# A change to a kernel

A Trainium2 kernel in Tile for eight cores. Each change is traced through the code before it is run; then its result is given, and at the end why.

## The inputs

From the reference program:

~~~python
kernel_name = 'mk_recurrent_d1_jaxref_r8_4da4af'
~~~

The reference program's inputs, by name, type and shape, before any split over the cores:

~~~text
L0_attn_x: bfloat16 [8, 512, 128]
L0_attn_Wkqv: bfloat16 [4, 128, 384]
L0_attn_Wm1: bfloat16 [4, 128, 256]
L0_attn_bm1: bfloat16 [4, 256]
L0_attn_Wm2: bfloat16 [4, 128, 128]
L0_attn_bm2: bfloat16 [4, 128]
L0_attn_gn_g: bfloat16 [4, 128]
L0_attn_gn_b: bfloat16 [4, 128]
L0_attn_Wf1: bfloat16 [4, 128, 256]
L0_attn_bf1: bfloat16 [4, 256]
L0_attn_Wf2: bfloat16 [4, 256, 128]
L0_attn_bf2: bfloat16 [4, 128]
L0_attn_ln_g: bfloat16 [4, 128]
L0_attn_ln_b: bfloat16 [4, 128]
L0_ffn_gate_w: bfloat16 [128, 8]
L0_ffn_w1: bfloat16 [8, 128, 512]
L0_ffn_b1: bfloat16 [8, 512]
L0_ffn_w2: bfloat16 [8, 512, 128]
L0_ffn_b2: bfloat16 [8, 128]
~~~

## The kernel

This version passes the check below.

~~~python
import numpy as np
import ml_dtypes
import concourse.bass as bass
import concourse.tile as tile
from concourse import mybir
from contextlib import ExitStack, contextmanager
BF = mybir.dt.bfloat16
FH = mybir.dt.float16
F32 = mybir.dt.float32
AF = mybir.ActivationFunctionType
OP = mybir.AluOpType
AX = mybir.AxisListType
L, S, D, NT, E = 4, 512, 128, 4, 8
ZS = 1.0 / 256.0
PS = 1.0 / 256.0
def input_shard_spec():
    return {"L0_attn_x": (("core_a", "core_b", "hbm"), None, None)}
def kernel(tc: tile.TileContext, ins: dict, outs: list) -> None:
    nc = tc.nc
    out = outs[0]
    V, A, P, T = nc.vector, nc.scalar, nc.gpsimd, nc.tensor
    eye = np.eye(128, dtype=np.float32)
    one = np.ones((128, 128), np.float32)
    tok = np.arange(512, dtype=np.float32).reshape(4, 128).T
    rn_np = (1.0 + np.sqrt(tok)) * np.sqrt(128.0) * ZS
    desc_np = np.tile(np.arange(8, 0, -1, dtype=np.float32)[None, :], (128, 4))
    cf_np = np.concatenate([rn_np, np.full((128, 4), -0.5), np.full((128, 4), 1e-5), desc_np], 1).astype(np.float32)
    blob = np.concatenate(
        [
            eye.astype(ml_dtypes.bfloat16).view(np.uint16),
            eye.astype(np.float16).view(np.uint16),
            (np.triu(one) * ZS).astype(np.float16).view(np.uint16),
            np.ascontiguousarray(cf_np).view(np.uint16),
        ],
        1,
    )
    c_d = nc.inline_tensor(np.ascontiguousarray(blob).view(np.float32), name="c_d")
    EPSM = float(1e-5 * PS * PS)
    with ExitStack() as es:
        cp = es.enter_context(tc.sbuf_pool(name="const", bufs=1))
        wk = es.enter_context(tc.sbuf_pool(name="work", bufs=2))
        sm = es.enter_context(tc.sbuf_pool(name="small", bufs=4))
        dr = es.enter_context(tc.tile_pool(name="dr", bufs=1, space=bass.MemoryType.DRAM))
        ps = es.enter_context(tc.psum_pool(name="ps", bufs=6))
        pm = es.enter_context(tc.psum_pool(name="pm", bufs=2))
        def pst(shape, dt=F32, name="c"):
            return ps.tile(shape, dt, tag="c", name=name)
        def pmt(shape, dt=F32, name="m"):
            return pm.tile(shape, dt, tag="m", name=name)
        X = cp.tile([128, 4, 128], BF, name="X")
        x_d = ins["L0_attn_x"][0]
        nc.sync.dma_start(out=X[:], in_=x_d.rearrange("(t p) d -> p t d", p=128))
        cst = cp.tile([128, blob.shape[1] // 2], F32, name="cst")
        nc.sync.dma_start(out=cst[:], in_=c_d[:])
        wkqv = [cp.tile([128, n, 384], BF, name=f"wkqv{n}") for n in (1, L - 1)]
        wm1 = [cp.tile([128, n, 256], BF, name=f"wm1{n}") for n in (1, L - 1)]
        wkqv_d = ins["L0_attn_Wkqv"].rearrange("l d f -> d l f")
        wm1_d = ins["L0_attn_Wm1"].rearrange("l d f -> d l f")
        nc.sync.dma_start(out=wkqv[0][:], in_=wkqv_d[:, 0:1, :])
        nc.sync.dma_start(out=wm1[0][:], in_=wm1_d[:, 0:1, :])
        gw = cp.tile([128, 8], BF, name="gw")
        nc.sync.dma_start(out=gw[:], in_=ins["L0_ffn_gate_w"][:, :])
        XP = cp.tile([128, 4, 128], BF, name="XP")
        nc.sync.dma_start(out=XP[:], in_=x_d.rearrange("(p k) d -> p k d", k=4))
        bm1r = cp.tile([1, L, 256], BF, name="bm1r")
        nc.sync.dma_start(out=bm1r[:], in_=ins["L0_attn_bm1"][:, :].unsqueeze(0))
        bm2r = cp.tile([1, L, 128], BF, name="bm2r")
        nc.sync.dma_start(out=bm2r[:], in_=ins["L0_attn_bm2"][:, :].unsqueeze(0))
        bf1r = cp.tile([1, L, 256], BF, name="bf1r")
        nc.sync.dma_start(out=bf1r[:], in_=ins["L0_attn_bf1"][:, :].unsqueeze(0))
        wm2 = cp.tile([128, L, 128], BF, name="wm2")
        nc.sync.dma_start(out=wm2[:], in_=ins["L0_attn_Wm2"].rearrange("l d f -> d l f"))
        wf1 = cp.tile([128, L, 256], BF, name="wf1")
        nc.sync.dma_start(out=wf1[:], in_=ins["L0_attn_Wf1"].rearrange("l d f -> d l f"))
        wf2 = cp.tile([128, L, 2, 128], BF, name="wf2")
        nc.sync.dma_start(out=wf2[:], in_=ins["L0_attn_Wf2"].rearrange("l (h p) d -> p l h d", p=128))
        lgB = cp.tile([128, L, 128], BF, name="lgB")
        nc.sync.dma_start(out=lgB[:], in_=ins["L0_attn_ln_g"][:, :].partition_broadcast(128))
        lbB = cp.tile([128, L, 128], BF, name="lbB")
        nc.sync.dma_start(out=lbB[:], in_=ins["L0_attn_ln_b"][:, :].partition_broadcast(128))
        nc.sync.dma_start(out=wkqv[1][:], in_=wkqv_d[:, 1:L, :])
        nc.sync.dma_start(out=wm1[1][:], in_=wm1_d[:, 1:L, :])
        w1 = cp.tile([128, E, 128, 4], BF, name="w1")
        nc.sync.dma_start(out=w1[:].rearrange("p e f c -> p e (f c)"), in_=ins["L0_ffn_w1"].rearrange("e d f -> d e f"))
        w2 = cp.tile([128, E, 4, 128], BF, name="w2")
        b1r = cp.tile([8, 128, 4], BF, name="b1r")
        b2r = cp.tile([8, 128], BF, name="b2r")
        R = cp.tile([128, 128], BF, name="R")
        ENG = [e.engine for e in (V, A, P, T)]
        @contextmanager
        def after_here(engs=None):
            with ExitStack() as st:
                seen = set()
                for i in reversed(list(nc.cur_bb.bb.instructions)):
                    if i.engine in (engs or ENG) and i.engine not in seen:
                        seen.add(i.engine)
                        st.enter_context(tc.issue_after(i))
                yield
        identb = cst[:, 0:64].bitcast(BF)
        ident, upper = cst[:, 64:128].bitcast(FH), cst[:, 128:192].bitcast(FH)
        cf = cst[:, 192:236]
        rn, nhalf, epst = cf[:, 0:4], cf[:, 4:8], cf[:, 8:12]
        desc = cf[:, 12:44].rearrange("p (t e) -> p t e", e=8)
        onesb = cp.tile([128, 128], BF, name="onesb")
        invN = cp.tile([128, 128], BF, name="invN")
        inv128 = cp.tile([128, 128], BF, name="inv128")
        cent = cp.tile([128, 128], FH, name="cent")
        ones1_t = cp.tile([1, 256], FH, name="ones1")
        epsc_t = cp.tile([1, 1], FH, name="epsc")
        ones1, epsc = ones1_t[:], epsc_t[:]
        V.memset(epsc, float(np.sqrt(128 * 1e-5)))
        warm = cp.tile([1, 1], FH, name="warm")
        A.activation(out=warm[:], in_=epsc, func=AF.Gelu)
        V.memset(ones1, 1.0)
        V.memset(onesb[:], 1.0)
        V.memset(invN[:], 1.0 / 65536.0)
        V.memset(inv128[:], 1.0 / 128.0)
        rows, NR = {}, 0
        for nm in ["L0_attn_gn_g", "L0_attn_gn_b", "L0_attn_bf2", "L0_attn_ln_g", "L0_attn_ln_b", "L0_attn_bm2"]:
            P.dma_start(out=R[NR : NR + 4, :], in_=ins[nm][:, :])
            rows[nm] = NR
            NR += 4
        def rsqrt(dst, src, n):
            P.tensor_tensor(out=dst, in0=src, in1=nhalf[:, 0:n], op=OP.pow)
        def stats(x, name, ts):
            m = cp.tile([128, len(ts), 2], F32, name=f"mv{name}")
            for k, t in enumerate(ts):
                st = sm.tile([128, 6], F32, name="st0")
                V.bn_stats(out=st[:], in_=x[:, t, :])
                V.bn_aggr(out=m[:, k, :], in_=st[:])
            v = sm.tile([128, 4], F32, name="ve0")[:, 0 : len(ts)]
            V.tensor_tensor(out=v, in0=m[:, :, 1], in1=epst[:, 0 : len(ts)], op=OP.add)
            r = cp.tile([128, len(ts)], F32, name=f"rstd{name}")
            rsqrt(r[:], v, len(ts))
            return m, r
        def new_h(first=False):
            h = wk.tile([128, 4, 132], FH, name="htok")
            (V if first else P).memset(h[:, :, 128:129], 1.0)
            return h
        htok = new_h(True)
        xnT = cp.tile([128, 512], FH, name="xnT")
        for hf in range(2):
            mv0, rstd0 = stats(X, f"a{hf}", (2 * hf, 2 * hf + 1))
            tp = pst([128, 2, 128], FH, "tp")
            for k in range(2):
                t = 2 * hf + k
                V.tensor_scalar(out=htok[:, t, 0:128], in0=X[:, t, :], scalar1=mv0[:, k, 0:1], scalar2=rstd0[:, k : k + 1], op0=OP.subtract, op1=OP.mult)
                T.transpose(tp[:, k, :], htok[:, t, 0:128], ident)
            A.activation(out=xnT[:, hf * 256 : hf * 256 + 256], in_=tp[:].rearrange("p t d -> p (t d)"), func=AF.Copy)
        PT = cp.tile([128, 32], F32, name="PT")
        def params():
            pt_ps = pmt([128, 64], BF, "pt_ps")
            T.transpose(pt_ps[:, 0:NR], R[0:NR, :], identb[0:NR, 0:NR])
            V.tensor_copy(out=PT[:, 0:NR], in_=pt_ps[:, 0:NR])
            V.tensor_scalar(out=cent[:], in0=ident, scalar1=-1.0 / 128.0, scalar2=None, op0=OP.add)
        def par(nm, i):
            return PT[:, rows[nm] + i : rows[nm] + i + 1]
        AT, W1f, W2h, Wbar, Wf2c, bfr, gbb, b2c = [], [], [], [], [], [], [], []
        def prep_a(l):
            tpw = pmt([128, 3, 128], BF, "tpw")
            for i in range(3):
                T.transpose(tpw[:, i, :], wkqv[l > 0][:, max(l - 1, 0), i * 128 : (i + 1) * 128], identb)
            wT = wk.tile([128, 3, 128], BF, name="wT")
            A.activation(out=wT[:], in_=tpw[:], func=AF.Copy)
            fold = pmt([128, 384], F32, "fold")
            T.matmul(fold[:, 0:128], lhsT=wT[:, 1, :], rhs=wT[:, 0, :], start=True, stop=True)
            T.matmul(fold[:, 128:384], lhsT=wT[:, 2, :], rhs=wm1[l > 0][:, max(l - 1, 0), :], start=True, stop=True)
            fw = cp.tile([128, 384], FH, name=f"fw{l}")
            A.activation(out=fw[:], in_=fold[:], func=AF.Copy)
            AT.append(fw[:, 0:128])
            W1f.append(fw[:, 128:384])
        def prep_b(l):
            h2 = cp.tile([128, 128], BF, name=f"w2h{l}")
            ws = sm.tile([128, 1], F32, name="ws")
            V.tensor_scalar(out=h2[:], in0=wm2[:, l, :], scalar1=0.5, scalar2=0.0, op0=OP.mult, op1=OP.add, accum_out=ws[:])
            W2h.append(h2)
            wb = cp.tile([128, 128], BF, name=f"wb{l}")
            V.tensor_scalar(out=wb[:], in0=invN[:], scalar1=ws[:], scalar2=None, op0=OP.mult)
            Wbar.append(wb)
            rs = sm.tile([128, 2], F32, name="rs")
            V.tensor_reduce(out=rs[:], in_=wf2[:, l, :, :], axis=AX.X, op=OP.add)
            V.tensor_scalar(out=rs[:], in0=rs[:], scalar1=1.0 / 128, scalar2=None, op0=OP.mult)
            wc = cp.tile([128, 2, 128], FH, name=f"wf2c{l}")
            for h in range(2):
                V.tensor_scalar(out=wc[:, h, :], in0=wf2[:, l, h, :], scalar1=rs[:, h : h + 1], scalar2=None, op0=OP.subtract)
            Wf2c.append(wc)
            cc = cp.tile([128, 2], BF, name=f"b2c{l}")
            V.tensor_copy(out=cc[:, 0:1], in_=par("L0_attn_bf2", l))
            V.tensor_scalar(out=cc[:, 1:2], in0=par("L0_attn_bm2", l), scalar1=PS, scalar2=None, op0=OP.mult)
            b2c.append(cc)
            bp = pmt([1, 256], F32, "bp")
            T.matmul(bp[:], lhsT=cc[:, 0:1], rhs=wf1[:, l, :], start=True, stop=True)
            br = cp.tile([1, 256], FH, name=f"bfr{l}")
            V.tensor_tensor(out=br[:], in0=bf1r[:, l, :], in1=bp[:], op=OP.subtract)
            bfr.append(br)
            g = cp.tile([128, 1], F32, name=f"gbb{l}")
            V.tensor_tensor(out=g[:], in0=par("L0_attn_gn_b", l), in1=par("L0_attn_bf2", l), op=OP.add)
            gbb.append(g)
        b2s = cp.tile([1, L, 128], BF, name="b2s")
        prep_a(0)
        fin = {}
        pieces = {}
        def hook(l, h):
            for f, off in pieces.get((l, h), ()):
                with after_here(), tc.high_priority(offset=off):
                    f()
        def evac(eng, dst, src):
            if eng is A:
                A.activation(out=dst, in_=src, func=AF.Copy)
            else:
                V.tensor_copy(out=dst, in_=src)
        def layer(l, hT, htok):
            last = l == L - 1
            HS = [slice(0, 256), slice(256, 512)]
            qT = wk.tile([128, 512], FH, name="qT")
            for hf in range(2):
                qp = pst([128, 256], F32, "qp")
                T.matmul(qp[:], lhsT=AT[l], rhs=hT[:, HS[hf]], start=True, stop=True)
                evac(A if hf == 0 else V, qT[:, HS[hf]], qp[:])
            hook(l, 0)
            Hp = pst([128, 3, 129], F32, "Hp")
            Hs = wk.tile([128, 3, 132], FH, name="Hs")
            for c in range(3):
                for t in range(c + 1):
                    T.matmul(Hp[:, c, :], lhsT=htok[:, t, 0:128], rhs=htok[:, t, 0:129], start=(t == 0), stop=(t == c))
            A.activation(out=Hs[:, :, 0:129], in_=Hp[:], func=AF.Copy, scale=ZS)
            sT = wk.tile([128, 4, 128], FH, name="sT")
            for hf in range(2):
                sp = pst([128, 2, 128], F32, "sp")
                for k in range(2):
                    t = 2 * hf + k
                    sl = slice(t * 128, (t + 1) * 128)
                    T.matmul(sp[:, k, :], lhsT=hT[:, sl], rhs=qT[:, sl], start=True, stop=True)
                V.tensor_tensor(out=sT[:, 2 * hf : 2 * hf + 2, :], in0=sp[:], in1=upper.unsqueeze(1).to_broadcast([128, 2, 128]), op=OP.mult)
            hook(l, 1)
            zs = wk.tile([128, 4, 128], FH, name="zs")
            rT = wk.tile([128, 512], FH, name="rT")
            for hf in range(2):
                tq = pst([128, 2], F32, "tq")
                zp = pst([128, 2, 128], F32, "zp")
                for dst, c0, c1 in ((tq, 128, 129), (zp, 0, 128)):
                    for k in range(2):
                        t = 2 * hf + k
                        sl = slice(t * 128, (t + 1) * 128)
                        o = dst[:, k, :] if dst is zp else dst[:, k : k + 1]
                        if t:
                            T.matmul(o, lhsT=qT[:, sl], rhs=Hs[:, t - 1, c0:c1], start=True, stop=False)
                        T.matmul(o, lhsT=sT[:, t, :], rhs=htok[:, t, c0:c1], start=(t == 0), stop=True)
                c1_ = sm.tile([128, 2], F32, name="c1")
                V.tensor_tensor(out=c1_[:], in0=tq[:], in1=rn[:, 2 * hf : 2 * hf + 2], op=OP.max)
                cc = sm.tile([128, 2], F32, name="cc")
                V.scalar_tensor_tensor(out=cc[:], in0=tq[:], scalar=-1.0, in1=c1_[:], op0=OP.mult, op1=OP.max)
                rc = sm.tile([128, 2], F32, name="rc")
                V.reciprocal(out=rc[:], in_=cc[:])
                evac(A, zs[:, 2 * hf : 2 * hf + 2, :], zp[:])
                rp = pst([128, 2, 128], F32, "rp")
                for k in range(2):
                    t = 2 * hf + k
                    dg = wk.tile([128, 128], FH, name="dg", bufs=4)
                    V.tensor_scalar(out=dg[:], in0=ident, scalar1=rc[:, k : k + 1], scalar2=None, op0=OP.mult)
                    T.matmul(rp[:, k, :], lhsT=zs[:, t, :], rhs=dg[:], start=True, stop=True)
                evac(A if hf == 0 else V, rT[:, HS[hf]], rp[:].rearrange("p k i -> p (k i)"))
                hook(l, 2 + hf)
            hb = wk.tile([128, 512], FH, name="hb")
            for hf in range(2):
                V.tensor_scalar(out=hb[:, HS[hf]], in0=hT[:, HS[hf]], scalar1=gbb[l][:], scalar2=None, op0=OP.add)
            pp = wk.tile([128, 512], FH, name="pp")
            pacc = sm.tile([128, 2], F32, name="pacc")
            pab = sm.tile([128, 2], BF, name="pab")
            ea = sm.tile([128, 2], F32, name="ea")
            eab = sm.tile([128, 2], BF, name="eab")
            mps = []
            mm = pst([128, 2], F32, "mm")
            for hf in range(2):
                ap_ = pst([128, 256], F32, "ap_")
                gp = pst([128, 256], F32, "gp")
                g2 = pst([128, 256], F32, "g2")
                for dst, h in ((ap_, 0), (gp, 1), (g2, 1)):
                    T.matmul(dst[:], lhsT=bm1r[:, l, h * 128 : h * 128 + 128], rhs=ones1, start=True, stop=False)
                for dst, h in ((ap_, 0), (gp, 1), (g2, 1)):
                    T.matmul(dst[:], lhsT=W1f[l][:, h * 128 : h * 128 + 128], rhs=rT[:, HS[hf]], start=False, stop=True)
                ab = wk.tile([128, 256], FH, name="ab")
                A.activation(out=ab[:], in_=ap_[:], func=AF.Copy, scale=PS)
                th = wk.tile([128, 256], FH, name="th")
                A.activation(out=th[:], in_=gp[:], func=AF.Tanh, scale=0.5)
                w = wk.tile([128, 256], FH, name="w")
                V.tensor_tensor(out=w[:], in0=g2[:], in1=ab[:], op=OP.mult)
                V.scalar_tensor_tensor(out=pp[:, HS[hf]], in0=th[:], scalar=1.0, in1=w[:], op0=OP.add, op1=OP.mult, accum_out=pacc[:, hf : hf + 1])
            hook(l, 4)
            for hf in range(2):
                mp = pst([128, 256], F32, "mp")
                T.matmul(mp[:], lhsT=b2s[:, l, :], rhs=ones1, start=True, stop=False)
                T.matmul(mp[:], lhsT=W2h[l][:], rhs=pp[:, HS[hf]], start=False, stop=True)
                mps.append(mp)
                sq = wk.tile([128, 256], BF, name="sq")
                A.activation(out=sq[:], in_=mp[:], func=AF.Square, accum_out=ea[:, hf : hf + 1])
            V.tensor_copy(out=pab[:], in_=pacc[:])
            T.matmul(mm[:, 0:1], lhsT=inv128[:], rhs=b2c[l][:, 1:2], start=True, stop=False)
            for hf in range(2):
                T.matmul(mm[:, 0:1], lhsT=Wbar[l][:], rhs=pab[:, hf : hf + 1], start=False, stop=(hf == 1))
            ms = sm.tile([128, 2], F32, name="ms")
            V.tensor_copy(out=ms[:, 0:1], in_=mm[:, 0:1])
            V.tensor_scalar(out=ms[:, 1:2], in0=ms[:, 0:1], scalar1=ms[:, 0:1], scalar2=EPSM, op0=OP.mult, op1=OP.subtract)
            V.tensor_copy(out=eab[:], in_=ea[:])
            m2 = pst([128, 1], F32, "m2")
            for hf in range(2):
                T.matmul(m2[:], lhsT=invN[:], rhs=eab[:, hf : hf + 1], start=(hf == 0), stop=(hf == 1))
            vv = sm.tile([128, 1], F32, name="vv")
            V.tensor_scalar(out=vv[:], in0=m2[:], scalar1=ms[:, 1:2], scalar2=None, op0=OP.subtract)
            rr = sm.tile([128, 1], F32, name="rr")
            rsqrt(rr[:], vv[:], 1)
            hook(l, 5)
            y = wk.tile([128, 512], FH, name="y")
            us = []
            for hf in range(2):
                u = wk.tile([128, 256], F32, name="u")
                V.tensor_scalar(out=u[:], in0=mps[hf][:], scalar1=ms[:, 0:1], scalar2=par("L0_attn_gn_g", l), op0=OP.subtract, op1=OP.mult)
                us.append(u)
            gl = [wk.tile([128, 512], FH, name=f"gl{h}") for h in range(2)]
            for hf in range(2):
                V.scalar_tensor_tensor(out=y[:, HS[hf]], in0=us[hf][:], scalar=rr[:], in1=hb[:, HS[hf]], op0=OP.mult, op1=OP.add)
            for hf in range(2):
                for h in range(2):
                    fp = pst([128, 256], F32, "fp")
                    T.matmul(fp[:], lhsT=bfr[l][:, h * 128 : (h + 1) * 128], rhs=ones1, start=True, stop=False)
                    T.matmul(fp[:], lhsT=wf1[:, l, h * 128 : (h + 1) * 128], rhs=y[:, HS[hf]], start=False, stop=True)
                    A.activation(out=gl[h][:, HS[hf]], in_=fp[:], func=AF.Gelu)
            hook(l, 6)
            nh = new_h() if not last else None
            hTn = wk.tile([128, 512], FH, name="hT") if not last else None
            dps = []
            for hf in range(2):
                dp = pst([128, 2, 129], F32, "dp")
                for k in range(2):
                    t = 2 * hf + k
                    sl = slice(t, 512, 4) if last else slice(t * 128, (t + 1) * 128)
                    if hf == 1:
                        T.matmul(dp[:, k, 128:129], lhsT=ones1[:, 0:128], rhs=epsc, start=True, stop=True)
                    T.matmul(dp[:, k, 0:128], lhsT=y[:, sl], rhs=cent[:], start=True, stop=False)
                    T.matmul(dp[:, k, 0:128], lhsT=gl[0][:, sl], rhs=Wf2c[l][:, 0, :], start=False, stop=False)
                    T.matmul(dp[:, k, 0:128], lhsT=gl[1][:, sl], rhs=Wf2c[l][:, 1, :], start=False, stop=True)
                dps.append(dp)
            hook(l, 7)
            for hf in range(2):
                dp = dps[hf]
                ve = sm.tile([128, 2], F32, name="ve")
                if hf == 0:
                    m4 = sm.tile([128, 2, 2], F32, name="m4")
                    for k in range(2):
                        s6 = sm.tile([128, 6], F32, name="s6")
                        V.bn_stats(out=s6[:], in_=dp[:, k, 0:128])
                        V.bn_aggr(out=m4[:, k, :], in_=s6[:])
                    V.tensor_scalar(out=ve[:], in0=m4[:, :, 1], scalar1=1e-5, scalar2=None, op0=OP.add)
                else:
                    for k in range(2):
                        sq = wk.tile([128, 129], BF, name="sq2")
                        A.activation(out=sq[:], in_=dp[:, k, :], func=AF.Square, scale=float(1.0 / np.sqrt(128.0)), accum_out=ve[:, k : k + 1])
                rs = sm.tile([128, 2], F32, name="rsd")
                rsqrt(rs[:], ve[:], 2)
                hs2 = slice(2 * hf, 2 * hf + 2)
                if not last:
                    xg = wk.tile([128, 2, 128], FH, name="xg")
                    V.tensor_tensor(out=xg[:], in0=dp[:, :, 0:128], in1=rs[:].unsqueeze(2).to_broadcast([128, 2, 128]), op=OP.mult)
                    tp = pst([128, 2, 128], FH, "tp")
                    for k in range(2):
                        T.transpose(tp[:, k, :], xg[:, k, :], ident)
                    tf = tp[:].rearrange("p t d -> p (t d)")
                    lg, lb = par("L0_attn_ln_g", l), par("L0_attn_ln_b", l)
                    if hf == 0:
                        A.activation(out=hTn[:, HS[hf]], in_=tf, func=AF.Identity, bias=lb, scale=lg)
                    else:
                        V.tensor_scalar(out=hTn[:, HS[hf]], in0=tf, scalar1=lg, scalar2=lb, op0=OP.mult, op1=OP.add)
                    xq = wk.tile([128, 2, 128], FH, name="xq")
                    V.tensor_tensor(out=xq[:], in0=xg[:], in1=lgB[:, l, :].unsqueeze(1).to_broadcast([128, 2, 128]), op=OP.mult)
                    P.tensor_tensor(out=nh[:, hs2, 0:128], in0=xq[:], in1=lbB[:, l, :].unsqueeze(1).to_broadcast([128, 2, 128]), op=OP.add)
                else:
                    xo = wk.tile([128, 2, 128], F32, name="xo")
                    for k in range(2):
                        V.scalar_tensor_tensor(out=xo[:, k, :], in0=dp[:, k, 0:128], scalar=rs[:, k : k + 1], in1=fin["G1"][:, 2 * hf + k, :], op0=OP.mult, op1=OP.mult)
                    V.tensor_tensor(out=fin["mine"][hf][:], in0=xo[:], in1=fin["X1"][:, hs2, :], op=OP.add)
            return hTn, nh
        xnP = cp.tile([128, 512], FH, name="xnP")
        def route():
            xp = pmt([128, 4, 128], BF, "xp")
            for t in range(4):
                T.transpose(xp[:, t, :], XP[:, t, :], identb)
            xT = cp.tile([128, 512], BF, name="xT")
            A.activation(out=xT[:], in_=xp[:].rearrange("p t d -> p (t d)"), func=AF.Copy)
            lp = pmt([128, 5, 8], F32, "lp")
            for t in range(4):
                T.matmul(lp[:, t, :], lhsT=xT[:, t * 128 : (t + 1) * 128], rhs=gw[:], start=True, stop=True)
            T.matmul(lp[:, 4, :], lhsT=onesb[:], rhs=gw[:], start=True, stop=True)
            mvp, rstdp = stats(XP, "p", (0, 1, 2, 3))
            A.activation(out=xnP[:].rearrange("d (k p) -> d k p", k=4), in_=xnT[:].rearrange("d (p k) -> d k p", k=4), func=AF.Copy)
            gsum = sm.tile([128, 8], F32, name="gsum")
            V.tensor_copy(out=gsum[:], in_=lp[:, 4, :])
            nm = sm.tile([128, 4], F32, name="nm")
            V.tensor_scalar(out=nm[:], in0=mvp[:, :, 0], scalar1=-1.0, scalar2=None, op0=OP.mult)
            lg = cp.tile([128, 4, 8], F32, name="lg")
            for t in range(4):
                V.scalar_tensor_tensor(out=lg[:, t, :], in0=gsum[:], scalar=nm[:, t : t + 1], in1=lp[:, t, :], op0=OP.mult, op1=OP.add)
            lm = sm.tile([128, 4], F32, name="lm")
            V.tensor_reduce(out=lm[:], in_=lg[:], axis=AX.X, op=OP.max)
            dd = cp.tile([128, 4, 8], F32, name="dd")
            V.tensor_tensor(out=dd[:], in0=lg[:], in1=lm[:].unsqueeze(2).to_broadcast([128, 4, 8]), op=OP.subtract)
            m8 = cp.tile([128, 4, 8], F32, name="m8")
            V.scalar_tensor_tensor(out=m8[:], in0=dd[:], scalar=0.0, in1=desc, op0=OP.is_ge, op1=OP.mult)
            fm = sm.tile([128, 4], F32, name="fm")
            V.tensor_reduce(out=fm[:], in_=m8[:], axis=AX.X, op=OP.max)
            sel = cp.tile([128, 4, 8], F32, name="sel")
            V.tensor_tensor(out=sel[:], in0=m8[:], in1=fm[:].unsqueeze(2).to_broadcast([128, 4, 8]), op=OP.is_equal)
            selb = cp.tile([128, 8, 4], BF, name="selb")
            V.tensor_copy(out=selb[:].rearrange("p e t -> p t e"), in_=sel[:])
            sp_ = pmt([32, 128], BF, "sp_")
            T.transpose(sp_[:], selb[:].rearrange("p e t -> p (e t)"), identb)
            sT32 = cp.tile([32, 128], BF, name="sT32")
            V.tensor_copy(out=sT32[:], in_=sp_[:])
            sd = dr.tile([8, 512], BF, name="sd")
            P.dma_start(out=sd[:, :].rearrange("e (t p) -> (e t) p", p=128), in_=sT32[:])
            selB = cp.tile([128, 8, 512], BF, name="selB")
            P.dma_start(out=selB[:], in_=sd[:, :].partition_broadcast(128))
            sel8 = cp.tile([8, 512], BF, name="sel8")
            P.dma_start(out=sel8[:], in_=sd[:, :])
            P.dma_start(out=b1r[:].rearrange("e f c -> e (f c)"), in_=ins["L0_ffn_b1"][:, :])
            P.dma_start(out=b2r[:], in_=ins["L0_ffn_b2"][:, :])
            P.dma_start(out=w2[:].rearrange("p e c d -> p e (c d)"), in_=ins["L0_ffn_w2"].rearrange("e (p c) d -> p e (c d)", p=128))
            V.tensor_tensor(out=dd[:], in0=dd[:], in1=rstdp[:].unsqueeze(2).to_broadcast([128, 4, 8]), op=OP.mult)
            te = cp.tile([128, 4, 8], F32, name="te")
            A.activation(out=te[:], in_=dd[:], func=AF.Tanh, scale=0.5)
            dn = cp.tile([128, 4, 8], F32, name="dn")
            V.tensor_scalar(out=dn[:], in0=te[:], scalar1=-1.0, scalar2=1.0, op0=OP.mult, op1=OP.add)
            V.reciprocal(out=dn[:], in_=dn[:])
            V.scalar_tensor_tensor(out=dn[:], in0=te[:], scalar=1.0, in1=dn[:], op0=OP.add, op1=OP.mult)
            cw = cp.tile([128, 4], F32, name="cw")
            V.tensor_reduce(out=cw[:], in_=dn[:], axis=AX.X, op=OP.add)
            V.reciprocal(out=cw[:], in_=cw[:])
            hcw = cp.tile([128, 4], F32, name="hcw")
            V.tensor_scalar(out=hcw[:], in0=cw[:], scalar1=0.5, scalar2=None, op0=OP.mult)
            fin.update(sel=sel, selB=selB, sel8=sel8, hcw=hcw)
        xm = cp.tile([128, 8, 512], FH, name="xm")
        hm = cp.tile([128, 4, 512], FH, name="hm")
        yacc = cp.tile([128, 4, 128], F32, name="yacc")
        ff = cp.tile([128, 4, 128], F32, name="ff")
        gg = cp.tile([128, 4, 128], F32, name="gg")
        G1 = cp.tile([128, 4, 128], F32, name="G1")
        X1 = cp.tile([128, 4, 128], F32, name="X1")
        def moe_xm(e):
            V.tensor_tensor(out=xm[:, e, :], in0=xnP[:], in1=fin["selB"][:, e, :], op=OP.mult)
        def moe_w1(i):
            c, hf = divmod(i, 2)
            hp = pmt([128, 256], F32, "hp")
            sl = slice(hf * 256, hf * 256 + 256)
            T.matmul(hp[:], lhsT=b1r[:, :, c], rhs=fin["sel8"][:, sl], start=True, stop=False)
            for e in range(E):
                T.matmul(hp[:], lhsT=w1[:, e, :, c], rhs=xm[:, e, sl], start=False, stop=(e == E - 1))
            A.activation(out=hm[:, c, sl], in_=hp[:], func=AF.Gelu)
        def moe_w2(i):
            e, hf = divmod(i, 2)
            yp = pmt([128, 2, 128], F32, "yp")
            ts = slice(2 * hf, 2 * hf + 2)
            for k in range(2):
                t = 2 * hf + k
                for c in range(4):
                    T.matmul(yp[:, k, :], lhsT=hm[:, c, t * 128 : (t + 1) * 128], rhs=w2[:, e, c, :], start=(c == 0), stop=(c == 3))
            if e == 0:
                V.tensor_copy(out=yacc[:, ts, :], in_=yp[:])
            else:
                V.copy_predicated(yacc[:, ts, :], fin["sel"][:, ts, e].unsqueeze(2).to_broadcast([128, 2, 128]).bitcast(mybir.dt.uint32), yp[:])
        def moe_end(t):
            hcw = fin["hcw"]
            bp2 = pmt([128, 128], F32, "bp2")
            T.matmul(bp2[:], lhsT=fin["sel8"][:, t * 128 : (t + 1) * 128], rhs=b2r[:], start=True, stop=True)
            V.tensor_tensor(out=ff[:, t, :], in0=yacc[:, t, :], in1=bp2[:], op=OP.add)
            tg = wk.tile([128, 128], F32, name="tg")
            A.activation(out=tg[:], in_=ff[:, t, :], func=AF.Tanh, scale=hcw[:, t : t + 1])
            V.tensor_scalar(out=ff[:, t, :], in0=ff[:, t, :], scalar1=hcw[:, t : t + 1], scalar2=None, op0=OP.mult)
            V.scalar_tensor_tensor(out=gg[:, t, :], in0=tg[:], scalar=1.0, in1=ff[:, t, :], op0=OP.add, op1=OP.mult)
            P.tensor_tensor(out=G1[:, t, :], in0=gg[:, t, :], in1=lgB[:, L - 1, :], op=OP.mult)
            P.tensor_tensor(out=X1[:, t, :], in0=gg[:, t, :], in1=lbB[:, L - 1, :], op=OP.mult)
            P.tensor_tensor(out=X1[:, t, :], in0=X1[:, t, :], in1=XP[:, t, :], op=OP.add)
        fin.update(G1=G1, X1=X1)
        def prep0():
            params()
            prep_b(0)
            V.tensor_scalar(out=b2s[:], in0=bm2r[:], scalar1=PS, scalar2=None, op0=OP.mult)
        def put(l, h, f, *a, off=-30):
            pieces.setdefault((l, h), []).append((lambda: f(*a), off))
        put(0, 0, route, off=-60)
        put(0, 2, prep0, off=0)
        put(0, 5, prep_a, 1)
        put(0, 6, prep_b, 1)
        put(1, 4, prep_a, 2)
        put(1, 5, prep_b, 2)
        put(1, 7, prep_a, 3)
        put(2, 5, prep_b, 3)
        for e in range(E):
            put(1, e // 2, moe_xm, e)
        seq = [(moe_w1, i) for i in range(8)] + [(moe_w2, i) for i in range(16)]
        slots = [(1, h) for h in range(3, 8)] + [(2, h) for h in range(8)] + [(3, h) for h in range(3)]
        for i, (f, a) in enumerate(seq):
            put(*slots[i * len(slots) // len(seq)], f, a)
        for t in range(4):
            put(3, 3 + t, moe_end, t)
        fin["mine"] = [cp.tile([128, 2, 128], BF, name=f"mine{i}") for i in range(2)]
        hT, htok = layer(0, xnT, htok)
        for l in range(1, L):
            hT, htok = layer(l, hT, htok)
        mine = fin["mine"]
        every = [cp.tile([128, 8, 256], BF, name=f"every{i}") for i in range(2)]
        with tc.collective(replica_groups=[list(range(8))], shared_outs=[every[0][:], every[1][:]], sems=2) as cc:
            for i in range(2):
                cc.remote_dma_broadcast_einops(every[i][:], mine[i][:].rearrange("p t d -> p (t d)"), remote_sem=cc.sems[i], repeat="R p f -> S p R f")
            for i in range(2):
                cc.wait_inc(cc.sems[i], 16, acquire=[every[i][:]])
        for i in range(2):
            nc.sync.dma_start(
                out=out[:, :, :].rearrange("r (p k) d -> p r k d", k=4)[:, :, 2 * i : 2 * i + 2, :],
                in_=every[i][:].rearrange("p r (k d) -> p r k d", d=128),
            )
~~~

## The check

Each version is built for the chip and then run in the instruction-level simulator with its race detector on. The run must end, and the outputs must be finite and agree with the reference within bounds. A version can fail by a data race, a semaphore race, a deadlock, NaN or inf, wrong values, a read of memory that it has not written, or a refusal by the build. The simulator fills memory that was never written with NaN and refuses most reads of bytes that still belong to an earlier tile. Tile gives a tile its slot at its first write; tiles of one tag take their slots in the order in which the code first writes them, while other ready work may be reordered; a deadlock over slots is found when the kernel is built. The race detector takes semaphore waits and drains, with what follows from them, as order. Queue order serves between TensorE's matmuls and transposes, except in the row-tile case below; on another engine it does not order a compute instruction's write after an earlier compute instruction's read, whatever the distance. It also counts as data races, when nothing orders them, two engines on one PSUM bank and 32-partition quadrant, reads included; two matmuls from different row tiles of one tiling mode into one bank and quadrant; and two Pool instructions in which different Q7 cores both read or both write the same 16 partitions, the cores being counted from each operand's start partition. A wait on an engine's compute instruction covers its earlier compute instructions. Most reads of SBUF or PSUM bytes last written under another tensor's name are refused, padding included.

## Change 1, to the kernel above

~~~diff
--- before.py
+++ after.py
@@ -62,8 +62,6 @@
         nc.sync.dma_start(out=gw[:], in_=ins["L0_ffn_gate_w"][:, :])
         XP = cp.tile([128, 4, 128], BF, name="XP")
         nc.sync.dma_start(out=XP[:], in_=x_d.rearrange("(p k) d -> p k d", k=4))
-        bm1r = cp.tile([1, L, 256], BF, name="bm1r")
-        nc.sync.dma_start(out=bm1r[:], in_=ins["L0_attn_bm1"][:, :].unsqueeze(0))
         bm2r = cp.tile([1, L, 128], BF, name="bm2r")
         nc.sync.dma_start(out=bm2r[:], in_=ins["L0_attn_bm2"][:, :].unsqueeze(0))
         bf1r = cp.tile([1, L, 256], BF, name="bf1r")
@@ -115,7 +113,8 @@
         V.memset(onesb[:], 1.0)
         V.memset(invN[:], 1.0 / 65536.0)
         V.memset(inv128[:], 1.0 / 128.0)
-        rows, NR = {}, 0
+        rows, NR = {}, 8
+        P.dma_start(out=R[0:8, :], in_=ins["L0_attn_bm1"].rearrange("l (h d) -> (l h) d", d=128))
         for nm in ["L0_attn_gn_g", "L0_attn_gn_b", "L0_attn_bf2", "L0_attn_ln_g", "L0_attn_ln_b", "L0_attn_bm2"]:
             P.dma_start(out=R[NR : NR + 4, :], in_=ins[nm][:, :])
             rows[nm] = NR
@@ -148,10 +147,14 @@
                 T.transpose(tp[:, k, :], htok[:, t, 0:128], ident)
             A.activation(out=xnT[:, hf * 256 : hf * 256 + 256], in_=tp[:].rearrange("p t d -> p (t d)"), func=AF.Copy)
         PT = cp.tile([128, 32], F32, name="PT")
+        bmA = cp.tile([128, L], F32, name="bmA")
+        bmG = cp.tile([128, L], F32, name="bmG")
         def params():
             pt_ps = pmt([128, 64], BF, "pt_ps")
             T.transpose(pt_ps[:, 0:NR], R[0:NR, :], identb[0:NR, 0:NR])
             V.tensor_copy(out=PT[:, 0:NR], in_=pt_ps[:, 0:NR])
+            V.tensor_scalar(out=bmA[:], in0=PT[:, 0:8:2], scalar1=PS, scalar2=None, op0=OP.mult)
+            V.tensor_scalar(out=bmG[:], in0=PT[:, 1:8:2], scalar1=0.5, scalar2=None, op0=OP.mult)
             V.tensor_scalar(out=cent[:], in0=ident, scalar1=-1.0 / 128.0, scalar2=None, op0=OP.add)
         def par(nm, i):
             return PT[:, rows[nm] + i : rows[nm] + i + 1]
@@ -235,57 +238,55 @@
             hook(l, 1)
             zs = wk.tile([128, 4, 128], FH, name="zs")
             rT = wk.tile([128, 512], FH, name="rT")
-            for hf in range(2):
-                tq = pst([128, 2], F32, "tq")
+            tq = pst([128, 4], F32, "tq")
+            def zmm(o, t, c0, c1):
+                sl = slice(t * 128, (t + 1) * 128)
+                if t:
+                    T.matmul(o, lhsT=qT[:, sl], rhs=Hs[:, t - 1, c0:c1], start=True, stop=False)
+                T.matmul(o, lhsT=sT[:, t, :], rhs=htok[:, t, c0:c1], start=(t == 0), stop=True)
+            for t in range(4):
+                zmm(tq[:, t : t + 1], t, 128, 129)
+            c1_ = sm.tile([128, 4], F32, name="c1")
+            V.tensor_tensor(out=c1_[:], in0=tq[:], in1=rn, op=OP.max)
+            cc = sm.tile([128, 4], F32, name="cc")
+            V.scalar_tensor_tensor(out=cc[:], in0=tq[:], scalar=-1.0, in1=c1_[:], op0=OP.mult, op1=OP.max)
+            rc = sm.tile([128, 4], F32, name="rc")
+            V.reciprocal(out=rc[:], in_=cc[:])
+            hook(l, 2)
+            for hf in range(2):
                 zp = pst([128, 2, 128], F32, "zp")
-                for dst, c0, c1 in ((tq, 128, 129), (zp, 0, 128)):
-                    for k in range(2):
-                        t = 2 * hf + k
-                        sl = slice(t * 128, (t + 1) * 128)
-                        o = dst[:, k, :] if dst is zp else dst[:, k : k + 1]
-                        if t:
-                            T.matmul(o, lhsT=qT[:, sl], rhs=Hs[:, t - 1, c0:c1], start=True, stop=False)
-                        T.matmul(o, lhsT=sT[:, t, :], rhs=htok[:, t, c0:c1], start=(t == 0), stop=True)
-                c1_ = sm.tile([128, 2], F32, name="c1")
-                V.tensor_tensor(out=c1_[:], in0=tq[:], in1=rn[:, 2 * hf : 2 * hf + 2], op=OP.max)
-                cc = sm.tile([128, 2], F32, name="cc")
-                V.scalar_tensor_tensor(out=cc[:], in0=tq[:], scalar=-1.0, in1=c1_[:], op0=OP.mult, op1=OP.max)
-                rc = sm.tile([128, 2], F32, name="rc")
-                V.reciprocal(out=rc[:], in_=cc[:])
+                for k in range(2):
+                    zmm(zp[:, k, :], 2 * hf + k, 0, 128)
                 evac(A, zs[:, 2 * hf : 2 * hf + 2, :], zp[:])
+            for hf in range(2):
                 rp = pst([128, 2, 128], F32, "rp")
                 for k in range(2):
                     t = 2 * hf + k
                     dg = wk.tile([128, 128], FH, name="dg", bufs=4)
-                    V.tensor_scalar(out=dg[:], in0=ident, scalar1=rc[:, k : k + 1], scalar2=None, op0=OP.mult)
+                    V.tensor_scalar(out=dg[:], in0=ident, scalar1=rc[:, t : t + 1], scalar2=None, op0=OP.mult)
                     T.matmul(rp[:, k, :], lhsT=zs[:, t, :], rhs=dg[:], start=True, stop=True)
                 evac(A if hf == 0 else V, rT[:, HS[hf]], rp[:].rearrange("p k i -> p (k i)"))
-                hook(l, 2 + hf)
+            hook(l, 3)
             hb = wk.tile([128, 512], FH, name="hb")
             for hf in range(2):
-                V.tensor_scalar(out=hb[:, HS[hf]], in0=hT[:, HS[hf]], scalar1=gbb[l][:], scalar2=None, op0=OP.add)
+                P.tensor_scalar(out=hb[:, HS[hf]], in0=hT[:, HS[hf]], scalar1=gbb[l][:], scalar2=None, op0=OP.add)
             pp = wk.tile([128, 512], FH, name="pp")
-            pacc = sm.tile([128, 2], F32, name="pacc")
             pab = sm.tile([128, 2], BF, name="pab")
-            ea = sm.tile([128, 2], F32, name="ea")
             eab = sm.tile([128, 2], BF, name="eab")
             mps = []
             mm = pst([128, 2], F32, "mm")
             for hf in range(2):
+                gp = pst([128, 256], F32, "gp")
                 ap_ = pst([128, 256], F32, "ap_")
-                gp = pst([128, 256], F32, "gp")
-                g2 = pst([128, 256], F32, "g2")
-                for dst, h in ((ap_, 0), (gp, 1), (g2, 1)):
-                    T.matmul(dst[:], lhsT=bm1r[:, l, h * 128 : h * 128 + 128], rhs=ones1, start=True, stop=False)
-                for dst, h in ((ap_, 0), (gp, 1), (g2, 1)):
-                    T.matmul(dst[:], lhsT=W1f[l][:, h * 128 : h * 128 + 128], rhs=rT[:, HS[hf]], start=False, stop=True)
+                for dst, h in ((gp, 1), (ap_, 0)):
+                    T.matmul(dst[:], lhsT=W1f[l][:, h * 128 : h * 128 + 128], rhs=rT[:, HS[hf]], start=True, stop=True)
+                th = wk.tile([128, 256], FH, name="th")
+                A.activation(out=th[:], in_=gp[:], func=AF.Tanh, bias=bmG[:, l : l + 1], scale=0.5)
                 ab = wk.tile([128, 256], FH, name="ab")
-                A.activation(out=ab[:], in_=ap_[:], func=AF.Copy, scale=PS)
-                th = wk.tile([128, 256], FH, name="th")
-                A.activation(out=th[:], in_=gp[:], func=AF.Tanh, scale=0.5)
+                A.activation(out=ab[:], in_=ap_[:], func=AF.Identity, bias=bmA[:, l : l + 1], scale=PS)
                 w = wk.tile([128, 256], FH, name="w")
-                V.tensor_tensor(out=w[:], in0=g2[:], in1=ab[:], op=OP.mult)
-                V.scalar_tensor_tensor(out=pp[:, HS[hf]], in0=th[:], scalar=1.0, in1=w[:], op0=OP.add, op1=OP.mult, accum_out=pacc[:, hf : hf + 1])
+                V.scalar_tensor_tensor(out=w[:], in0=gp[:], scalar=PT[:, 2 * l + 1 : 2 * l + 2], in1=ab[:], op0=OP.add, op1=OP.mult)
+                V.scalar_tensor_tensor(out=pp[:, HS[hf]], in0=th[:], scalar=1.0, in1=w[:], op0=OP.add, op1=OP.mult, accum_out=pab[:, hf : hf + 1])
             hook(l, 4)
             for hf in range(2):
                 mp = pst([128, 256], F32, "mp")
@@ -293,15 +294,15 @@
                 T.matmul(mp[:], lhsT=W2h[l][:], rhs=pp[:, HS[hf]], start=False, stop=True)
                 mps.append(mp)
                 sq = wk.tile([128, 256], BF, name="sq")
-                A.activation(out=sq[:], in_=mp[:], func=AF.Square, accum_out=ea[:, hf : hf + 1])
-            V.tensor_copy(out=pab[:], in_=pacc[:])
+                A.activation(out=sq[:], in_=mp[:], func=AF.Square, accum_out=eab[:, hf : hf + 1])
             T.matmul(mm[:, 0:1], lhsT=inv128[:], rhs=b2c[l][:, 1:2], start=True, stop=False)
             for hf in range(2):
                 T.matmul(mm[:, 0:1], lhsT=Wbar[l][:], rhs=pab[:, hf : hf + 1], start=False, stop=(hf == 1))
             ms = sm.tile([128, 2], F32, name="ms")
             V.tensor_copy(out=ms[:, 0:1], in_=mm[:, 0:1])
             V.tensor_scalar(out=ms[:, 1:2], in0=ms[:, 0:1], scalar1=ms[:, 0:1], scalar2=EPSM, op0=OP.mult, op1=OP.subtract)
-            V.tensor_copy(out=eab[:], in_=ea[:])
+            mg = sm.tile([128, 1], F32, name="mg")
+            V.tensor_scalar(out=mg[:], in0=ms[:, 0:1], scalar1=par("L0_attn_gn_g", l), scalar2=-1.0, op0=OP.mult, op1=OP.mult)
             m2 = pst([128, 1], F32, "m2")
             for hf in range(2):
                 T.matmul(m2[:], lhsT=invN[:], rhs=eab[:, hf : hf + 1], start=(hf == 0), stop=(hf == 1))
@@ -314,7 +315,7 @@
             us = []
             for hf in range(2):
                 u = wk.tile([128, 256], F32, name="u")
-                V.tensor_scalar(out=u[:], in0=mps[hf][:], scalar1=ms[:, 0:1], scalar2=par("L0_attn_gn_g", l), op0=OP.subtract, op1=OP.mult)
+                A.activation(out=u[:], in_=mps[hf][:], func=AF.Identity, bias=mg[:], scale=par("L0_attn_gn_g", l))
                 us.append(u)
             gl = [wk.tile([128, 512], FH, name=f"gl{h}") for h in range(2)]
             for hf in range(2):
@@ -486,7 +487,7 @@
         def put(l, h, f, *a, off=-30):
             pieces.setdefault((l, h), []).append((lambda: f(*a), off))
         put(0, 0, route, off=-60)
-        put(0, 2, prep0, off=0)
+        put(0, 1, prep0, off=0)
         put(0, 5, prep_a, 1)
         put(0, 6, prep_b, 1)
         put(1, 4, prep_a, 2)
~~~

### Trace

**Step 1. The hunks in order.**
- Hunk 1 drops the const tile `bm1r` and its sync DMA.
- Hunk 2 starts `NR` at 8 and fills `R[0:8]` from bm1 by a Pool DMA.
- Hunk 3 adds const tiles `bmA` and `bmG`, [128,4] F32, filled in `params()`.
- Hunk 4 makes one `tq` of [128,4] for all four token tiles, widens `c1`, `cc`, `rc` to 4 columns, moves `hook(l, 2)` before the `zp` loop and `hook(l, 3)` after the `rp` loop, and puts `hb` on Pool. It also drops `g2` and the bias matmuls, makes `gp` and `ap_` single matmuls with bias in the activations, and accumulates into the BF tile `pab`.
- Hunk 5 accumulates squares into the BF tile `eab`, drops both copies and adds `mg`.
- Hunk 6 moves `u` to ScalarE.
- Hunk 7 moves `prep0` from (0,2) to (0,1).

**Step 2. Is every row of `R` written, and do the row numbers agree?**
The six names take rows 8–11, 12–15, 16–19, 20–23, 24–27 and 28–31, and `NR` ends at 32. `R[0:32]` is then fully written, eight rows by the new DMA. The transpose `pt_ps[:, 0:NR]` uses `identb[0:32, 0:32]`; `pt_ps` has 64 columns and `PT` has 32. It fits to the last column. `par` reads through `rows`, so it moves with the shift.

**Step 3. Does the bm1 rearrangement give the columns that are read?**
"l (h d) -> (l h) d" with d=128 gives row 2l+h. For l=0 rows 0 and 1, for l=2 rows 4 and 5, for l=3 rows 6 and 7. `PT[:, 0:8:2]` is columns 0, 2, 4, 6, the a half; `PT[:, 1:8:2]` is 1, 3, 5, 7, the gate half. Each gives four columns, as `bmA` and `bmG` have. `PT[:, 2 * l + 1 : 2 * l + 2]` is column 7 at l=3, still bm1. The old code took `h * 128` with h=1 for the gate, so the halves match.

**Step 4. Do the biases keep their values?**
Old `ab` was PS·(Wr+b). New `ab` is Identity(PS·Wr + PS·b), with `bmA` scaled by PS. Old `th` was tanh(0.5·(Wr+b)); the new bias is 0.5·b. Old `w` was (Wr+b)·ab; the new `scalar_tensor_tensor` computes (gp + b)·ab. The Trainium skill's ScalarE page gives `func(scale * in + bias)`, which is this form. Values agree within rounding.

**Step 5. Could layer 0 read `bmG`, `bmA` or `PT` before they exist?**
`put(0, 1, prep0, off=0)` runs `params()` in `hook(0, 1)`, before the tanh of layer 0 in code order. The first readers after it are `gbb[0]` for `hb`, `bmG`, `bmA`, then `cent`, `bfr[0]` and `b2s`. All are created inside that call, so the Python lists are filled too. Tile draws the read-after-write edges. Route comes before, at (0,0), and does not call `par`.

**Step 6. The single `tq`: accumulation groups.**
t=0 is one matmul with start and stop; t=1, 2, 3 are each a start on `Hs[:, t-1]` then a stop on `sT`. Groups close one after another. `start` at t=2 clears the bank's bits but not the data, and columns 0 and 1 receive no further add. Column 3 closes last. `rn` has four columns, t in order, and `rc[:, t : t + 1]` now uses t instead of k, matching the width. The V chain then reads complete columns.

**Step 7. Slots of the PSUM tag "c", six buffers.**
First writes in order: tq, zp0, zp1, rp0, rp1, gp0, ap0, gp1, ap1, mp0, mp1, mm, m2, fp. tq is released after `cc`, which needs only tq and `c1_`. zp goes when `zs` is copied. rp needs `zs` and `dg`, neither of which waits for later PSUM tiles. At the long-lived stretch mp0, mp1, mm and m2 make four, and `u` releases the mps before fp must complete. Dropping `g2` lowers demand. For l=3 the count is the same. No slot waits on a later tile of its own tag.

**Step 8. Could the moved hooks form a cycle?**
`after_here` adds edges from new instructions to ones already traced, so every edge points backward in code order. Pool `hb` now sits behind `hook(l, 3)`, where moe_end 0 puts Pool work at l=3; that work needs `yacc`, filled by pieces up to (3,2). `hb` itself needs `hT` and `gbb`, and the later `rr` follows it. Tag "m" with two slots is first used by route (xp, lp, sp_), then pt_ps, bp, in traced order; lp's readers do not need pt_ps. No loop appears.

**Step 9. Pool operands for `hb`.**
`hT`, `gbb` and `hb` are SBUF tiles on partitions 0–127, so no PSUM operand reaches Pool. Every Pool operand here starts at partition 0, so core k serves the same 16 partitions in each. The V reader of `hb`, the `y` instruction, gets its wait from Tile.

**Step 10. PSUM sharing of `gp`.**
ScalarE reads it for tanh and VectorE for `w`. Two reads of one bank on two engines would collide, but the same tile is involved and Tile serializes any same-bank pair of two engines within a tensor. In `w`, in0 is PSUM and in1 `ab` is SBUF, within the one-PSUM-tensor limit.

**Step 11. `u` on ScalarE.**
Old: (mp − m)·g. New: g·mp + mg, with `mg` = m·g·(−1). Equal. `mg` is F32 [128,1], and pointer bias with pointer scale occurs already in `hTn`. `mg` is written by V after `ms`; four buffers in `sm` cover it.

**Step 12. `accum_out` into BF tiles.**
`accum_out=pab[:, hf : hf + 1]` and `accum_out=eab[:, hf : hf + 1]` replace an F32 accumulator plus a copy. Values: the sum is formed in fp32 and rounded once on output, as the copy rounded, so Wbar and invN matmuls see nearly the same numbers. Both columns are written (hf 0 and 1) before the matmuls. Legality: the skill's accumulator note rejects int32 only; on bf16 the Trainium skill does not say. A builder check for low-precision accumulation is possible here, and the printed lines do not show whether it reaches `accum_out` or only reductions. This stays open.

**Step 13. Space and remaining names.**
`bm1r` leaves 2 KiB per partition; the additions are tens of bytes. No line still names `bm1r`, `g2`, `pacc` or `ea`.

**Step 14. Weighing.**
Values, order, slots and PSUM sharing close. The riskiest access is the bf16 accumulator output; its arithmetic closes on the matmuls that took bf16 operands anyway, while its acceptance by the build is the one open item. A refusal would come before any run. The forecast is a pass, with H as the main alternative.

Verdict before the run: it passes the check (chance of passing: 68 in 100).

### Result

The version was refused by the build.

~~~text
ValueError: Not accumulating in float32! This might be a precision bug. Fix or silence `with nc.allow_low_precision(reason=...):`
~~~

## Trying a fix

Step 12 left this open: "Not accumulating in float32!" answers an `accum_out` into BF, though the message names no line. Both `pab` (VectorE) and `eab` (ScalarE) are BF `accum_out` targets, so both get F32 accumulators, then BF copies for the matmuls. Silencing would only loosen the check.

~~~diff
--- before.py
+++ after.py
@@ -272,5 +272,7 @@
                 P.tensor_scalar(out=hb[:, HS[hf]], in0=hT[:, HS[hf]], scalar1=gbb[l][:], scalar2=None, op0=OP.add)
             pp = wk.tile([128, 512], FH, name="pp")
+            pacc = sm.tile([128, 2], F32, name="pacc")
             pab = sm.tile([128, 2], BF, name="pab")
+            ea = sm.tile([128, 2], F32, name="ea")
             eab = sm.tile([128, 2], BF, name="eab")
             mps = []
@@ -287,5 +289,5 @@
                 w = wk.tile([128, 256], FH, name="w")
                 V.scalar_tensor_tensor(out=w[:], in0=gp[:], scalar=PT[:, 2 * l + 1 : 2 * l + 2], in1=ab[:], op0=OP.add, op1=OP.mult)
-                V.scalar_tensor_tensor(out=pp[:, HS[hf]], in0=th[:], scalar=1.0, in1=w[:], op0=OP.add, op1=OP.mult, accum_out=pab[:, hf : hf + 1])
+                V.scalar_tensor_tensor(out=pp[:, HS[hf]], in0=th[:], scalar=1.0, in1=w[:], op0=OP.add, op1=OP.mult, accum_out=pacc[:, hf : hf + 1])
             hook(l, 4)
             for hf in range(2):
@@ -295,5 +297,6 @@
                 mps.append(mp)
                 sq = wk.tile([128, 256], BF, name="sq")
-                A.activation(out=sq[:], in_=mp[:], func=AF.Square, accum_out=eab[:, hf : hf + 1])
+                A.activation(out=sq[:], in_=mp[:], func=AF.Square, accum_out=ea[:, hf : hf + 1])
+            V.tensor_copy(out=pab[:], in_=pacc[:])
             T.matmul(mm[:, 0:1], lhsT=inv128[:], rhs=b2c[l][:, 1:2], start=True, stop=False)
             for hf in range(2):
@@ -304,4 +307,5 @@
             mg = sm.tile([128, 1], F32, name="mg")
             V.tensor_scalar(out=mg[:], in0=ms[:, 0:1], scalar1=par("L0_attn_gn_g", l), scalar2=-1.0, op0=OP.mult, op1=OP.mult)
+            V.tensor_copy(out=eab[:], in_=ea[:])
             m2 = pst([128, 1], F32, "m2")
             for hf in range(2):
~~~

Both accumulators become F32, and each copy writes both BF columns before the matmuls that read them, as in the passing kernel. The two small tiles add tens of bytes per partition, less than dropping `bm1r` freed, and no PSUM slot. The refusal came before any run, so a second fault in the moved hooks, the wide `tq` or the Pool `hb` may still be hidden; the trace found none there, so a pass is likely. Chance of passing: 86 in 100.

The patched version passed the check.

The pass confirms that F32 accumulators meet the builder's rule; the patched version was not run on a chip. The patch cures the fault for the check and gives up one part of the change: the two dropped copies return. The forecast's "tens of bytes" is low once padded: two tiles of four buffers at 32 bytes make 256, still under the 2 KiB freed. No run tested the other hunks alone. The message names no line and the patch mends both outputs at once, so the runs do not show whether the ScalarE output `eab` alone would have been refused.

## Why change 1 failed

The builder's rule, as the message puts it, is that an accumulation that the builder checks must go to float32 unless the kernel explicitly allows low precision. Here it looks at an accumulator output, whichever dtype `out` has: `pp` is FH and `sq` is BF in both passing versions.

Before the change `pacc` and `ea` were F32, with `V.tensor_copy` rounding afterwards. The other `accum_out` targets, `ws` and `ve`, are F32 too.

On a chip. The build refuses this version, so no program exists and nothing reaches a chip.

The trace in hindsight. Step 12 quoted the right operands but left the refusal open: "the printed lines do not show whether it reaches `accum_out` or only reductions." Step 14 then weighed that as a pass.

The assumption was that sound arithmetic would carry the change through. The removed F32 tiles followed by rounding copies pointed the other way. The int32 note cited there concerns another restriction and could not clear bf16. The patched version keeps the rounding that Step 12 found sound and moves it back into copies.

Step 5 also lists later readers out of order: after `bmG`, `bmA` and the `PT` column read by `w`, `b2s` is read first (the `mp` matmul), then `bfr[0]`, then `cent`. It also says that all are created inside that call, but the tiles `bmA`, `bmG`, `PT`, `cent` and `b2s` are created earlier and only filled there. Its conclusion holds, since all are filled in `prep0`. Step 8 says that tag "m" is first used by `route`; `prep_a(0)` runs before the layers and writes `tpw` and `fold` under that tag first. Step 13's "tens of bytes" is also low once padded: `bmA` and `bmG` take 32 bytes each and the four buffers of `mg` take 128, so these additions make 192 bytes per partition, still under the 2 KiB freed. The runs showed no second fault.

To carry over. When a change redirects `accum_out` from an F32 tile into a bf16 one to drop a rounding copy, look for an enclosing `nc.allow_low_precision`; without it this builder can refuse, however sound the rounding.
